# A change to a kernel

A Trainium2 kernel in raw Bass. Each change is traced through the code before it is run; then its result is given, and at the end why.

## The inputs

From the reference program:

~~~python
kernel_name = 'mk_adj_ffn_d1_adj_256_90e4c5'
~~~

The reference program's inputs, by name, type and shape:

~~~text
x: float32 [4096, 256]
adj: float32 [4096, 4096]
L0_gnn_W: float32 [256, 256]
L0_gnn_a: float32 [512]
L0_ffn_Wr: float32 [256, 8]
L0_ffn_br: float32 [8]
L0_ffn_ln_g: float32 [8, 256]
L0_ffn_ln_b: float32 [8, 256]
L0_ffn_W1: float32 [8, 256, 1024]
L0_ffn_b1: float32 [8, 1024]
L0_ffn_W2: float32 [8, 1024, 256]
L0_ffn_b2: float32 [8, 256]
~~~

## The kernel

This version passes the check below. Parts that the changes do not touch are left out, as marked.

~~~python
from contextlib import ExitStack
import concourse.bass as bass
from concourse import mybir
ALU = mybir.AluOpType
ACT = mybir.ActivationFunctionType
F32 = mybir.dt.float32
F16 = mybir.dt.float16
BF16 = mybir.dt.bfloat16
U32 = mybir.dt.uint32
I32 = mybir.dt.int32
P = 128
SLOPE = 0.2
LN_EPS = 1e-5
MASKED = 1.0e15
LOSCALE = 1024.0
DUMP = 256
PSCALE = 1024.0
def build(nc, x, adj, gnn_w, gnn_a, w_r, b_r, ln_g, ln_b, w1, b1, w2, b2, out):
    N, D = x.shape
    E = w_r.shape[1]
    HID = w1.shape[2]
    T = N // P
    KD = D // P
    HC = HID // P
    G = 4
    GJ = T // G
    GW = GJ * P
    HALF = N // 2
    S = 2
    R = S * P
    REGION = N + R
    ROW = D + 4
    RING = 4
    CHUNKS = 4
    CW = KD * HID // 2
    GS = G - 1
    TS = GS * GJ
    XC = 8
    TC = T // XC
    FT = 2 * N // R + E - 1
    assert D == 256 and HID == 1024 and E == 8 and CW == 1024 and T % 4 == 0 and FT % 2 == 1
    rows_dram = nc.dram_tensor("rows_dram", [E * REGION, ROW], F32, kind="Internal").ap()
    wsplit_dram = nc.dram_tensor("wsplit_dram", [E * CHUNKS, P, 2 * CW], F16, kind="Internal").ap()
# ... lines 44 to 48 left out
    with ExitStack() as ctx:
        def sb(name, shape, dt, stack=ctx):
            return stack.enter_context(nc.sbuf_tensor(name, shape, dt))
        def sem(name):
            return ctx.enter_context(nc.semaphore(name))
        def row_like(buffer, start, width):
            return buffer[:, start:start + width]
        tp = [ctx.enter_context(nc.psum_tensor(f"tp{u}", [P, GW], F32)) for u in range(2)]
        acc = [ctx.enter_context(nc.psum_tensor(f"acc{u}", [P, 2 * D], F32)) for u in range(2)]
        xt_ps = ctx.enter_context(nc.psum_tensor("xt_ps", [P, 512], F32))
        rt_ps = ctx.enter_context(nc.psum_tensor("rt_ps", [P, 512], F32))
# ... lines 60 to 70 left out
        front = ExitStack()
# ... lines 72 to 75 left out
        sc = [sb(f"sc{u}", [P, N], F32, front) for u in range(2)]
        wh = sb("wh", [P, TS, 2, D], F16, front)
        wh32 = sb("wh32", [P, GJ, D], F32, front)
        pt_hi = [sb(f"pt_hi{g}", [P, GW], F16, front) for g in range(GS)]
        pt_lo = [sb(f"pt_lo{g}", [P, GW], F16, front) for g in range(GS)]
        pt32 = sb("pt32", [P, GW], F32, front)
        x_late = sb("x_late", [P, N], F32, front)
        wsp = [sb(f"wsp{u}", [P, 2 * CW], F16, front) for u in range(2)]
        xn = [sb(f"xn{u}", [P, D], F32, front) for u in range(2)]
        xnt = [sb(f"xnt{u}", [P, D], F32, front) for u in range(2)]
        rows = [sb(f"rows{r}", [P, ROW], F32, front) for r in range(RING)]
        w_r_sb = sb("w_r_sb", [P, KD, E], F32, front)
        b_r_rep = sb("b_r_rep", [P, E], F32, front)
        s_col8 = sb("s_col8", [P, T], F32, front)
# ... lines 90 to 105 left out
        first = sb("first", [P, 1], F32, front)
# ... lines 107 to 116 left out
        posb = sb("posb", [P, E], F32, front)
        junk = [sb(f"junk{k}", [P, E], F32, front) for k in range(2)]
        slotf = sb("slotf", [P, 2], F32, front)
        slot = [sb(f"slot{r}", [P, 2], U32, front) for r in range(RING)]
        x_early = row_like(sc[0], 0, N).rearrange("p (t d) -> p t d", d=D)
        x_rest = row_like(x_late, 0, N).rearrange("p (t d) -> p t d", d=D)
        wf = [row_like(x_late, u * CW, CW) for u in range(2)]
        wcat = row_like(sc[1], 0, KD * (D + 2)).rearrange("p (k n) -> p k n", k=KD)
        a_rep = row_like(sc[1], 1024, 2 * D).rearrange("p (k n) -> p k n", k=2)
        wa_rep = row_like(sc[1], 1536, KD * P).rearrange("p (k n) -> p k n", k=KD)
        bst = row_like(sc[1], 2048, T * 6).rearrange("p (t n) -> p t n", t=T)
        mean, var, rstd, s_col, gap = (row_like(sc[1], 2560 + T * k, T) for k in range(5))
        xn4 = [xn[0], xn[1], row_like(sc[1], 1792, D), row_like(sc[1], 2264, D)]
        wjunk = [row_like(sc[1], 3072 + k * 2 * D, 2 * D) for k in range(KD)]
        zrow = sb("zrow", [P, S * ROW], F32, front)
        tb = sb("tb", [1, 3 * E * FT], F32, front)
# ... lines 133 to 135 left out
        ffn_stack = ExitStack()
        w_sb = sb("w_sb", [P, E * CHUNKS * 2 * CW], F16, ffn_stack)
        w_blocks = w_sb[:, :].rearrange("p (b z n) -> p b z n", z=2, n=CW)
        b2_rep = sb("b2_rep", [P, E * D], F32, ffn_stack)
        xs = [sb(f"xs{u}", [P, S, ROW], F32, ffn_stack) for u in range(2)]
# ... lines 141 to 148 left out
        dump = sb("dump", [P, S], F32, ffn_stack)
# ... lines 150 to 158 left out
        s_wp = sem("w_chunk_rest_done")
        s_ve = sem("ln_var_eps_step")
        s_du = sem("dump_rows_done")
# ... lines 162 to 193 left out
        s_lo = sem("p_lo_done")
# ... lines 195 to 206 left out
        s_pos = sem("positions_done")
        s_slot = sem("slots_done")
        s_top2 = sem("router_step")
        s_next = sem("next_rows_step")
        s_sc = [sem(f"rows_scattered{r}") for r in range(RING)]
        s_xr = [sem(f"x_tile_loaded{r}") for r in range(RING)]
        s_wf = [sem(f"w_chunk_loaded{u}") for u in range(2)]
        s_wc = [sem(f"w_chunk_hi_loaded{u}") for u in range(2)]
        s_wsp = sem("w_chunk_split")
        s_wst = [sem(f"w_chunk_stored{u}") for u in range(2)]
        s_tab = sem("table_done")
        s_tail_in = sem("tail_rows_done")
        s_tail = sem("tails_zeroed")
        s_ge = sem("gate_exp_done")
        s_we = [sem(f"w_expert_back{e}") for e in range(E)]
        s_wr = sem("w_ready_in_order")
# ... lines 223 to 239 left out
        def chain(eng, sem_, base):
            n = [0]
            def link(ins):
                n[0] += 1
                ins.then_inc(sem_, 1)
                eng.wait_ge(sem_, base + n[0])
            return link, n
        X1 = 4
        TOP = 4
        YI = S + 1
        YA = 2 * S
        def apart(eng):
            eng.sem_inc(s_apart, 1)
        def within(i, first, last):
            return not isinstance(i, int) or first <= i <= last
        TO = T // 2
        def chunks(chunk):
            for c in range(XC + 1):
                chunk(c, c * TC)
        def steps(eng, body, ahead):
            for i in range(RING):
                body(i, i % RING)
            with eng.Fori(1, T // RING - 1) as o:
                for r in range(RING):
                    body(RING * o + r, r)
            for i in range(T - RING, T + ahead):
                body(i, i % RING)
        def x_tile(i):
            return x_early[:, i, :] if i < T // 2 else x_rest[:, i - T // 2, :]
        @block.sync
        def _(sp):
            for c in range(XC):
                dst = x_early if c < XC // 2 else x_rest
                at = (c % (XC // 2)) * TC
                sp.dma_start(dst[:, at:at + TC, :], x_view[:, c * TC:(c + 1) * TC, :]).then_inc(s_x[c], 16)
                if c == 0:
                    sp.dma_start(wcat[:, :, 0:D], gnn_w.rearrange("(k p) n -> p k n", p=P)).then_inc(s_par, 16)
                    sp.dma_start(a_rep[:, :, :],
                                 gnn_a.rearrange("(o k d) -> o k d", o=1, k=2).broadcast_to([P, 2, D])).then_inc(s_par, 16)
            def load_adj(i, h):
                sp.dma_start(adj_sb[:, h * HALF:(h + 1) * HALF], adj_tiles[i, :, h * HALF:(h + 1) * HALF]).then_inc(s_adj[h], 16)
            def load_w(e, q):
                src = w1_view[e, q] if q < 2 else w2_view[e, q - 2]
                dst = wf[q % 2]
                if q >= 2:
                    dst = dst.rearrange("p (c d) -> p c d", d=D)
                sp.dma_start(dst, src).then_inc(s_wf[q % 2], 16)
            def store_w(e, q):
                sp.wait_ge(s_wsp, CHUNKS * e + q + 1)
                sp.dma_start(wsplit_dram[CHUNKS * e + q], wsp[q % 2][:, :]).then_inc(s_wst[q % 2], 16)
            load_adj(0, 0)
            load_adj(0, 1)
            with nc.allow_non_contiguous_dma(reason="one column for each partition"):
                sp.dma_start(g_cols[:, :, :], ln_g.rearrange("e (k p) -> p e k", p=P)).then_inc(s_par2, 16)
                sp.dma_start(b_cols[:, :, :], ln_b.rearrange("e (k p) -> p e k", p=P)).then_inc(s_par2, 16)
                sp.dma_start(b1_cols[:, :, :], b1.rearrange("e (c p) -> p e c", p=P)).then_inc(s_par2, 16)
            sp.dma_start(w_r_sb[:, :, :], w_r.rearrange("(k p) e -> p k e", p=P)).then_inc(s_par2, 16)
            sp.dma_start(b_r_rep[:, :], b_r.rearrange("(o e) -> o e", o=1).broadcast_to([P, E])).then_inc(s_par2, 16)
            def store_x1(n, r):
                sp.wait_ge(s_x1, X1 * n + 3)
                sp.dma_start(out_view[:, bass.ds(n, 1), :].rearrange("p a d -> p (a d)"), x1[r][:, :]).then_inc(s_out, 16)
            def load_x1(n, r, first):
                if not first:
                    sp.wait_ge(s_row, n - RING + 1)
                    apart(sp)
                    sp.wait_ge(s_out, 16 * (n - RING + 2))
                    apart(sp)
                sp.dma_start(x1[r][:, :], x_view[:, bass.ds(n, 1), :].rearrange("p a d -> p (a d)")).then_inc(s_xr[r], 16)
            def tile_step(e, first=False, last=False):
                for q in range(CHUNKS):
                    i = CHUNKS * e + q
                    if not first:
                        store_x1(i - RING, q)
                    for h in range(2):
                        if not (last and q == CHUNKS - 1):
                            sp.wait_ge(s_mk[h], i + 1)
                            load_adj(i + 1, h)
                    if not (first and q < 2):
                        sp.wait_ge(s_wsp, i - 1)
                    load_w(e, q)
                    if q >= 1:
                        store_w(e, q - 1)
                    elif not first:
                        store_w(e - 1, CHUNKS - 1)
                    load_x1(i, q, first)
            sp.wait_ge(s_pc, 8)
            sp.dma_start(out[N:N + R, :].rearrange("(s p) d -> p s d", p=P),
                         zrow[:, 0:S * D].rearrange("p (s d) -> p s d", s=S)).then_inc(s_out, 16)
            sp.wait_ge(s_xnt_ps, T)
            tile_step(0, first=True)
            with sp.Fori(1, E - 1) as e:
                tile_step(e)
            tile_step(E - 1, last=True)
            store_w(E - 1, CHUNKS - 1)
            for u in range(2):
                sp.wait_ge(s_wst[u], 16 * E * CHUNKS // 2)
            def load_chunk(j):
                sp.dma_start(w_sb[:, j * 2 * CW:(j + 1) * 2 * CW], wsplit_dram[j]).then_inc(s_we[j // CHUNKS], 16)
            for h in range(2):
                sp.wait_ge(s_mk[h], T)
            for q in range(CHUNKS):
                load_chunk(q)
            for n in range(T - RING, T):
                store_x1(n, n % RING)
            sp.wait_ge(s_tail_in, 1)
            for k in range(0, E, 2):
                row = sp.value_load(tail_row[0:1, k:k + 1], min_val=0, max_val=E * REGION - R)
                sp.dma_start(rows_dram[bass.ds(row, R), :].rearrange("(s p) d -> p s d", p=P),
# ... lines 348 to 359 left out
            for e in range(E):
                if e + 1 < E:
                    for q in range(CHUNKS):
                        load_chunk(CHUNKS * (e + 1) + q)
                sp.wait_ge(s_we[e], 16 * CHUNKS)
                sp.sem_inc(s_wr, CHUNKS)
            sp.wait_ge(s_ysc, 16 * S * FT)
        @block.gpsimd
        def _(pool):
# ... lines 369 to 397 left out
            def diagonal(n, u):
                for h in range(2):
                    pool.wait_ge(s_mk[h], n + 1)
                diag = bias_sb[u][:, bass.ds(n * P, P)]
                pool.tensor_tensor(diag, diag, off_diag[:, :], ALU.mult).then_inc(s_dg, 1)
            def cast_w(e, q):
                if not (isinstance(e, int) and e == 0 and q < 2):
                    pool.wait_ge(s_wst[q % 2], 16 * (2 * e + q // 2))
                    apart(pool)
                src = w1_view[e, q] if q < 2 else w2_view[e, q - 2]
                dst = wsp[q % 2][:, 0:CW]
                if q >= 2:
                    dst = dst.rearrange("p (c d) -> p c d", d=D)
                pool.dma_start(dst, src).then_inc(s_wc[q % 2], 16)
            def split_w(e, q):
                i = CHUNKS * e + q
                u = q % 2
                pool.wait_ge(s_lo, GS * i + 2)
                pool.wait_ge(s_wf[u], 16 * (2 * e + q // 2 + 1))
                pool.wait_ge(s_wc[u], 16 * (2 * e + q // 2 + 1))
                pool.tensor_tensor(wf[u], wf[u], wsp[u][:, 0:CW], ALU.subtract).then_inc(s_wp, 1)
                pool.wait_ge(s_wp, i + 1)
                apart(pool)
                pool.tensor_scalar(wsp[u][:, CW:2 * CW], wf[u], LOSCALE, 0.0, ALU.mult, ALU.add).then_inc(s_wsp, 1)
            def row_scales(n, u):
                pool.wait_ge(s_mv1, n + 1)
                apart(pool)
                pool.tensor_scalar(va[u][:, 0:1], mv1[:, 1:2], 1.0 + LN_EPS, LN_EPS * LN_EPS, ALU.mult, ALU.add).then_inc(s_ve, 1)
                pool.tensor_scalar(va[u][:, 1:2], mv1[:, 1:2], 1.0, LN_EPS, ALU.mult, ALU.add).then_inc(s_ve, 1)
                if within(n, 2, T):
                    pool.wait_ge(s_lg_used, n - 1)
                pool.wait_ge(s_ve, 2 * n + 2)
                apart(pool)
                pool.tensor_tensor(rs[u][:, :], va[u][:, :], half_neg[:, 0:2], ALU.pow).then_inc(s_r1, 1)
                pool.wait_ge(s_r1, n + 1)
                apart(pool)
                pool.tensor_scalar(g2[u][:, :], va[u][:, 0:1], rs[u][:, 0:1], rs[u][:, 1:2], ALU.mult, ALU.mult).then_inc(s_g2, 1)
            def gates(n, u, r):
                pool.wait_ge(s_ge, n + 1)
                pool.wait_ge(s_top2, TOP * n + 3)
                apart(pool)
                pool.tensor_scalar(both[:, :], exp_gap[u][:, :], 1.0, 1.0, ALU.mult, ALU.add).then_inc(s_gt, 1)
                pool.tensor_copy(rows[r][:, D:D + 1], dest[:, bass.ds(n, 1)]).then_inc(s_meta, 1)
                pool.wait_ge(s_gt, 4 * n + 1)
                apart(pool)
                pool.tensor_tensor(first[:, :], both[:, :], neg_one[:, :], ALU.pow).then_inc(s_gt, 1)
                pool.tensor_scalar(rows[r][:, D + 3:D + 4], idxf[u][:, 0:1], 1.0, 1.0, ALU.mult, ALU.add).then_inc(s_meta, 1)
                pool.wait_ge(s_gt, 4 * n + 2)
                pool.tensor_tensor(rows[r][:, D + 1:D + 2], exp_gap[u][:, :], first[:, :], ALU.mult).then_inc(s_gt, 1)
                pool.wait_ge(s_gt, 4 * n + 3)
                pool.tensor_tensor(rows[r][:, D + 2:D + 3], first[:, :], rows[r][:, D + 1:D + 2], ALU.subtract).then_inc(s_gt, 1)
            def scatter_rows(n, u, r):
                pool.wait_ge(s_slot, n + 1)
                pool.wait_ge(s_meta, 2 * n + 2)
                pool.wait_ge(s_gt, 4 * n + 4)
                apart(pool)
                for k in range(2):
                    pool.indirect_dma_start(
                        out=rows_dram[:, :], out_offset=bass.IndirectOffsetOnAxis(ap=slot[r][:, k:k + 1], axis=0),
                        in_=rows[r][:, :], in_offset=None).then_inc(s_sc[r], 16)
            def step(e, q):
                i = CHUNKS * e + q
                u = q % 2
                if within(i, 0, T - 2):
                    cast_w(e + (q + 1) // CHUNKS, (q + 1) % CHUNKS)
                if within(i, 3, T + 2):
                    gates(i - 3, 1 - u, (q + 1) % RING)
                    scatter_rows(i - 3, 1 - u, (q + 1) % RING)
                if within(i, 0, T - 1):
                    split_w(e, q)
                if within(i, 0, T - 3):
                    diagonal(i + 2, u)
                if within(i, 1, T):
                    row_scales(i - 1, 1 - u)
            cast_w(0, 0)
            diagonal(0, 0)
            diagonal(1, 1)
            for q in range(CHUNKS):
                step(0, q)
            with pool.Fori(1, E - 1) as e:
                for q in range(CHUNKS):
                    step(e, q)
            for i in range(T - CHUNKS, T + 3):
                step(i // CHUNKS, i % CHUNKS)
            for r in range(RING):
                pool.wait_ge(s_sc[r], 32 * T // RING)
            pool.wait_ge(s_av, G * T)
            pool.wait_ge(s_tab, 1)
            pool.iota(dump[:, :], [[P, S]], base=N, channel_multiplier=1,
                      allow_small_or_imprecise_dtypes=True).then_inc(s_du, 1)
            pool.wait_ge(s_du, 1)
            def index(o, u):
                t = 2 * o + u
                e = pool.value_load(table_e[0:1, bass.ds(t, 1)], min_val=0, max_val=E - 1)
                pool.wait_ge(s_xs[u], 16 * (o + 1))
                if within(t, 1, FT):
                    pool.wait_ge(s_yi, YI * t)
                apart(pool)
                for s in range(S):
                    pool.tensor_scalar(dz[:, s:s + 1], xs[u][:, s, D + 3:D + 4], 0.0, dump[:, s:s + 1], ALU.is_equal,
# ... lines 498 to 514 left out
            def scatter_y(t, u):
                pool.wait_ge(s_yi, YI * t + YI)
                pool.wait_ge(s_y, t + 1)
                apart(pool)
                for s in range(S):
                    pool.indirect_dma_start(
                        out=out[:, :], out_offset=bass.IndirectOffsetOnAxis(ap=yidx[u][:, s:s + 1], axis=0),
                        in_=y_sb[:, s, :], in_offset=None, compute_op=ALU.add).then_inc(s_ysc, 16)
# ... lines 523 to 535 left out
        def _(pe):
            pe.wait_ge(s_pc, 8)
            def project_t(i, k4):
                u = k4 % 2
                pe.wait_ge(s_xn, i + 1)
                if within(i, 2, T):
                    pe.wait_ge(s_xnt, i - 1)
                for k in range(KD):
                    m = pe.transpose(tp[u][:, k * P:(k + 1) * P], xn4[k4][:, k * P:(k + 1) * P], ident[:, :])
                m.then_inc(s_xnt_ps, 1)
            def project(i, u):
                pe.wait_ge(s_xnt, i + 1)
                if within(i, 2, T):
                    pe.wait_ge(s_whl, i - 1)
                    pe.wait_ge(s_tr, 2 * i - 2)
                for k in range(KD):
                    pe.matmul(tp[u][:, 512:512 + D + 2], xnt[u][:, k * P:(k + 1) * P], wcat[:, k, :],
                              start=(k == 0), stop=(k == KD - 1))
                for k in range(KD):
                    m = pe.matmul(acc[u][:, 0:P], wa_rep[:, k, :], xnt[u][:, k * P:(k + 1) * P],
                                  start=(k == 0), stop=(k == KD - 1))
                m.then_inc(s_wh, 1)
            def first_steps(c, start):
                for k in range(min(TC, T + 2 - start)):
                    first_step(start + k, k)
            def first_step(i, k):
                u = k % 2
                if within(i, 0, T - 1):
                    project_t(i, k)
                if isinstance(i, int) and i == 1:
                    pe.wait_ge(s_wa, 1)
                if within(i, 1, T):
                    project(i - 1, 1 - u)
            chunks(first_steps)
            def p_transpose(i, u, g):
                if g % 2 == 0:
                    pe.wait_ge(s_e[g // 2], i + 1)
                if g == 1:
                    if within(i, 1, T):
                        pe.wait_ge(s_hi, G * i)
                elif g > 1 or within(i, 1, T):
                    pe.wait_ge(s_lo, GS * i + max(g - 1, 0))
                for c in range(GJ):
                    m = pe.transpose(tp[g % 2][:, c * P:(c + 1) * P], sc[u][:, (GJ * g + c) * P:(GJ * g + c + 1) * P], ident[:, :])
                m.then_inc(s_t, 1)
            def av(i, u, g):
                o = acc[u][:, 0:D]
                if g < GS:
                    pe.wait_ge(s_lo, GS * i + g + 1)
                else:
                    pe.wait_ge(s_hi, G * i + G)
# ... lines 587 to 598 left out
            def router_t(i, r):
                pe.wait_ge(s_row, i + 1)
                for k in range(KD):
                    m = pe.transpose(xt_ps[:, k * P:(k + 1) * P], rows[r][:, k * P:(k + 1) * P], ident[:, :])
                m.then_inc(s_xlp, 1)
            def router_mm(i):
                pe.wait_ge(s_xlt, i + 1)
                if within(i, 1, T):
                    pe.wait_ge(s_slot, i)
                for k in range(KD):
                    m = pe.matmul(rt_ps[:, 0:E], xnt[0][:, k * P:(k + 1) * P], w_r_sb[:, k, :], start=(k == 0), stop=(k == KD - 1))
                m.then_inc(s_lg, 1)
            def router_pos(i):
                pe.wait_ge(s_oh, i + 1)
                pe.matmul(rt_ps[:, 16:16 + E], tri[:, :], oh[:, :], start=True, stop=True)
                pe.matmul(rt_ps[:, 32:32 + E], ones[:, :], oh[:, :], start=True, stop=True).then_inc(s_pos, 1)
# ... lines 615 to 637 left out
            def ffn_t(o, u):
                pe.wait_ge(s_xs[u], 16 * (o + 1))
                if within(2 * o + u, 1, FT):
                    pe.wait_ge(s_xg, 2 * o + u)
                for k in range(KD):
                    for s in range(S):
                        m = pe.transpose(xt_ps[:, k * R + s * P:k * R + (s + 1) * P], xs[u][:, s, k * P:(k + 1) * P], ident[:, :])
                m.then_inc(s_xtp, 1)
            def expert_of(t):
                return pe.value_load(table_e[0:1, bass.ds(t, 1)], min_val=0, max_val=E - 1)
            def up(t):
                e = expert_of(t)
                pe.wait_ge(s_wr, e * CHUNKS + CHUNKS)
                pe.wait_ge(s_xh, t + 1)
                for c in range(HC):
# ... lines 653 to 686 left out
            def pair(o):
                up(2 * o + 1)
                ffn_t(o + 1, 0)
                down(2 * o, 0)
                up(2 * o + 2)
                ffn_t(o + 1, 1)
                down(2 * o + 1, 1)
# ... lines 694 to 703 left out
        def _(act):
            def mask(n, u, h):
                act.wait_ge(s_adj[h], 16 * (n + 1))
                if within(n, 2, T):
                    act.wait_ge(s_b, n - 1)
                cols = slice(h * HALF, (h + 1) * HALF)
                act.activation(bias_sb[u][:, cols], adj_sb[:, cols], ACT.Relu, bias=big[:, 0:1], scale=-3.0e38).then_inc(s_mk[h], 1)
            def first_steps(c, start):
                if XC - 2 <= c < XC:
                    mask(0, 0, c - XC + 2)
                for k in range(min(TC, T + 2 - start)):
                    first_step(start + k, k % 2)
            def first_step(i, u):
                if within(i, 0, T - 1):
                    act.wait_ge(s_xnt_ps, i + 1)
                    if within(i, 2, T):
                        act.wait_ge(s_wh, i - 1)
                    act.activation(xnt[u][:, :], tp[u][:, 0:D], ACT.Copy).then_inc(s_xnt, 1)
                if within(i, 1, T):
                    n, v = i - 1, 1 - u
                    act.wait_ge(s_wh, n + 1)
                    dst = wh32[:, n - TS, :] if n >= TS else wh[:, n, 0, :]
                    act.activation(dst, tp[v][:, 512:512 + D], ACT.Copy).then_inc(s_whh, 1)
                    act.activation(t_row[:, n * P:(n + 1) * P], acc[v][:, 0:P], ACT.Copy, scale=-1.0).then_inc(s_tr, 1)
                    act.activation(t2_row[:, n * P:(n + 1) * P], acc[v][:, 0:P], ACT.Copy, scale=-SLOPE).then_inc(s_tr, 1)
            act.wait_ge(s_ds, 1)
            act.activation(early[:, :], big[:, :], ACT.Copy)
            chunks(first_steps)
            def exps(n, u, h):
                if h == 0:
                    act.wait_ge(s_b, n + 1)
                cols = slice(h * HALF, (h + 1) * HALF)
                act.activation(sc[u][:, cols], sc[u][:, cols], ACT.Exp, bias=mn[u][:, 0:1], scale=-1.0,
                               accum_out=rsum[u][:, h:h + 1]).then_inc(s_e[h], 1)
            def p_hi(i, g):
                act.wait_ge(s_t, G * i + g + 1)
                if within(i, 1, T):
                    act.wait_ge(s_av, G * i + g - 3)
                dst = pt_hi[g] if g < GS else pt32
                act.activation(dst[:, :], tp[g % 2][:, :], ACT.Copy, scale=PSCALE).then_inc(s_hi, 1)
            def gate_exp(n, u):
                act.wait_ge(s_top, n + 1)
                if within(n, 2, T):
                    act.wait_ge(s_gt, 4 * n - 4)
                act.activation(exp_gap[u][:, :], gap_l[u][:, :], ACT.Exp).then_inc(s_ge, 1)
            def router(n):
                act.wait_ge(s_xlp, n + 1)
                act.activation(xnt[0][:, :], xt_ps[:, 0:D], ACT.Copy).then_inc(s_xlt, 1)
            def attend(i, r):
                u = r % 2
                now = within(i, 0, T - 1)
                ahead = within(i, 0, T - 3)
                if now:
                    p_hi(i, 0)
                    p_hi(i, 1)
# ... lines 759 to 761 left out
                if within(i, 2, T + 1):
                    router(i - 2)
                if now:
                    p_hi(i, 2)
                if within(i, 0, T - 2):
                    exps(i + 1, 1 - u, 0)
                if now:
                    p_hi(i, 3)
                if within(i, 0, T - 2):
                    exps(i + 1, 1 - u, 1)
                if within(i, 2, T + 1):
                    gate_exp(i - 2, u)
            mask(1, 1, 0)
            mask(1, 1, 1)
            exps(0, 0, 0)
            exps(0, 0, 1)
            steps(act, attend, 2)
            act.wait_ge(s_tail_in, 1)
            for k in range(1, E, 2):
# ... lines 781 to 783 left out
            def load_x(o, u):
                if within(o, 1, FT):
                    act.wait_ge(s_yi, YI * (2 * o + u - 1))
                row = act.value_load(table_row[0:1, bass.ds(2 * o + u, 1)], min_val=0, max_val=E * REGION - R)
                act.dma_start(xs[u][:, :, :], rows_dram[bass.ds(row, R), :].rearrange("(s p) d -> p s d", p=P)).then_inc(s_xs[u], 16)
            def expert_of(t):
                return act.value_load(table_e[0:1, bass.ds(t, 1)], min_val=0, max_val=E - 1)
            def scaled(t):
                e = expert_of(t)
                act.wait_ge(s_xtp, t + 1)
                if within(t, 1, FT):
                    act.wait_ge(s_xh, t)
                for k in range(KD):
                    ins = act.activation(xg[:, k * R:(k + 1) * R], xt_ps[:, k * R:(k + 1) * R], ACT.Identity,
                                         bias=b_cols[:, bass.ds(e, 1), k], scale=g_cols[:, bass.ds(e, 1), k])
                ins.then_inc(s_xg, 1)
            def gelu(t):
                e = expert_of(t)
                for c in range(HC):
                    if c % (HC // 2) == 0:
                        act.wait_ge(s_g1, 2 * t + 1 + c // (HC // 2))
                        if c == 0 and within(t, 1, FT):
                            act.wait_ge(s_hh, t)
                    ins = act.activation(hf[:, c * R:(c + 1) * R], tp[c // 4][:, (c % 4) * R:(c % 4 + 1) * R], ACT.Gelu,
                                         bias=b1_cols[:, bass.ds(e, 1), c])
                    if c % (HC // 2) == HC // 2 - 1:
                        ins.then_inc(s_ge1, 1)
            act.wait_ge(s_tab, 1)
            for r in range(RING):
                act.wait_ge(s_sc[r], 32 * T // RING)
            act.wait_ge(s_tail, 16 * E)
            act.wait_ge(s_av, G * T)
            load_x(0, 0)
            load_x(0, 1)
            scaled(0)
            def pair(o, first=False, last=False):
                scaled(2 * o + 1)
                if first:
                    load_x(o + 1, 0)
                gelu(2 * o)
                if not first:
                    load_x(o + 1, 0)
                scaled(2 * o + 2)
                gelu(2 * o + 1)
                if not last:
                    load_x(o + 1, 1)
            pair(0, first=True)
# ... lines 831 to 835 left out
        def _(dve):
            link, n = chain(dve, s_ds, 0)
            link(dve.memset(big[:, :], MASKED))
            def project_a():
                dve.wait_ge(s_par, 16 * 2)
                dve.wait_ge(s_pc, 8)
                for k in range(KD):
                    for h in range(2):
                        ins = dve.tensor_tensor_reduce(wjunk[k][:, h * D:(h + 1) * D], wcat[:, k, 0:D], a_rep[:, h, :], 1.0, 0.0,
                                                       ALU.mult, ALU.add, wcat[:, k, D + h:D + h + 1])
                link(ins)
                for k in range(KD):
                    ins = dve.tensor_scalar(wa_rep[:, k, :], ones[:, :], wcat[:, k, D + 1:D + 2], None, ALU.mult)
                ins.then_inc(s_wa, 1)
            def stats(i):
                dve.bn_stats(bst[:, i, :], x_tile(i)).then_inc(s_st, 1)
# ... lines 852 to 865 left out
            def normalise(i, k):
                if within(i, TC, T):
                    dve.wait_ge(s_xnt_ps, i - TC + 1)
                dve.tensor_scalar(xn4[k][:, :], x_tile(i), mean[:, i:i + 1], rstd[:, i:i + 1],
                                  ALU.subtract, ALU.mult).then_inc(s_xn, 1)
            def first_steps(c, start):
                more = c + 1 < XC
# ... lines 873 to 884 left out
            def first_step(i, k):
                if within(i, 0, T - 3):
                    normalise(i + 2, (k + 2) % TC)
                if within(i, 2, T + 1):
                    n, u = i - 2, k % 2
                    dve.wait_ge(s_whh, n + 1)
                    ins = dve.tensor_copy(s_col[:, n:n + 1], tp[u][:, 512 + D:512 + D + 1])
                    if n < TS:
                        ins = dve.tensor_tensor(wh[:, n, 1, :], tp[u][:, 512:512 + D], wh[:, n, 0, :], ALU.subtract)
                    ins.then_inc(s_whl, 1)
# ... lines 895 to 914 left out
            def scores(n, u, h):
                if within(n, 2, T):
                    dve.wait_ge(s_t, G * (n - 2) + 2 * h + 2)
                cols = slice(h * HALF, (h + 1) * HALF)
                dve.scalar_tensor_tensor(out=sc[u][:, cols], in0=t_row[:, cols], scalar=s_col8[:, bass.ds(n, 1)],
                                         in1=t2_row[:, cols], op0=ALU.add, op1=ALU.min).then_inc(s_c, 1)
            def masked(n, u):
                dve.wait_ge(s_c, 2 * n + 2)
                dve.wait_ge(s_dg, n + 1)
                apart(dve)
                dve.tensor_tensor_reduce(sc[u][:, :], sc[u][:, :], bias_sb[u][:, :], 1.0, 3.0e38,
                                         ALU.add, ALU.min, mn[u][:, 0:1]).then_inc(s_b, 1)
            def p_lo(i, g):
                dve.wait_ge(s_hi, G * i + g + 1)
                dve.scalar_tensor_tensor(out=pt_lo[g][:, :], in0=tp[g % 2][:, :], scalar=PSCALE, in1=pt_hi[g][:, :],
                                         op0=ALU.mult, op1=ALU.subtract).then_inc(s_lo, 1)
            def row_sum(n, u):
                dve.wait_ge(s_e[1], n + 1)
                dve.tensor_scalar(rinv[:, 0:1], rsum[u][:, 0:1], rsum[u][:, 1:2], PSCALE, ALU.add, ALU.mult).then_inc(s_x1, 1)
            def row_reciprocal(n):
                dve.wait_ge(s_x1, X1 * n + 1)
                dve.reciprocal(rinv[:, 1:2], rinv[:, 0:1]).then_inc(s_x1, 1)
            def add_attention(n, u, r, o):
                dve.wait_ge(s_av, G * n + G)
                dve.wait_ge(s_x1, X1 * n + 2)
                dve.wait_ge(s_xr[r], 16 * (o + 1))
                apart(dve)
                dve.scalar_tensor_tensor(out=x1[r][:, :], in0=acc[u][:, 0:D], scalar=rinv[:, 1:2], in1=x1[r][:, :],
                                         op0=ALU.mult, op1=ALU.add).then_inc(s_x1, 1)
            def stats1(n, r):
                dve.wait_ge(s_x1, X1 * n + 3)
                apart(dve)
                dve.bn_stats(bs1[:, :], x1[r][:, :]).then_inc(s_x1, 1)
            def moments1(n):
                dve.wait_ge(s_x1, X1 * n + 4)
                if within(n, 1, T):
                    dve.wait_ge(s_ve, 2 * n)
                apart(dve)
                dve.bn_aggr(mv1[:, :], bs1[:, :]).then_inc(s_mv1, 1)
            def normalise1(n, u, r, o):
                dve.wait_ge(s_r1, n + 1)
                dve.wait_ge(s_mv1, n + 1)
                if within(n, RING, T):
                    dve.wait_ge(s_sc[r], 32 * o)
                apart(dve)
                dve.tensor_scalar(rows[r][:, 0:D], x1[r][:, :], mv1[:, 0:1], rs[u][:, 0:1], ALU.subtract,
                                  ALU.mult).then_inc(s_row, 1)
            def logits(n, u):
                dve.wait_ge(s_lg, n + 1)
                dve.wait_ge(s_g2, n + 1)
                apart(dve)
                dve.scalar_tensor_tensor(out=lg[:, :], in0=rt_ps[:, 0:E], scalar=g2[u][:, 0:1], in1=b_r_rep[:, :],
                                         op0=ALU.mult, op1=ALU.add).then_inc(s_lg_used, 1)
            def largest(n):
                dve.wait_ge(s_lg_used, n + 1)
                apart(dve)
                dve.max(top8[:, :], lg[:, :]).then_inc(s_top2, 1)
            def experts(n):
                dve.wait_ge(s_top2, TOP * n + 1)
                apart(dve)
                dve.max_index(idx8[:, :], top8[:, :], lg[:, :]).then_inc(s_top2, 1)
            def keep_top(n, u):
                dve.tensor_tensor(gap_l[u][:, :], top8[:, 1:2], top8[:, 0:1], ALU.subtract).then_inc(s_top, 1)
                if within(n, 2, T):
                    dve.wait_ge(s_meta, 2 * n - 2)
                dve.wait_ge(s_top2, TOP * n + 2)
                apart(dve)
                dve.tensor_copy(idxf[u][:, :], idx8[:, 0:2]).then_inc(s_top2, 1)
            def one_hots(n, u):
                dve.wait_ge(s_top2, TOP * n + 3)
                dve.tensor_scalar(oh1[:, :], iota_e[:, :], idxf[u][:, 0:1], None, ALU.is_equal)
                dve.tensor_scalar(oh2[:, :], iota_e[:, :], idxf[u][:, 1:2], None, ALU.is_equal).then_inc(s_top2, 1)
            def both_hots(n):
                dve.wait_ge(s_top2, TOP * n + 4)
                dve.tensor_tensor(oh[:, :], oh1[:, :], oh2[:, :], ALU.add).then_inc(s_oh, 1)
            def positions(n):
                dve.wait_ge(s_pos, n + 1)
                dve.tensor_tensor(posb[:, :], rt_ps[:, 16:16 + E], count[:, :], ALU.add).then_inc(s_next, 1)
            def choose_rows(n):
                dve.wait_ge(s_next, 2 * n + 1)
                dve.tensor_tensor(count[:, :], rt_ps[:, 32:32 + E], count[:, :], ALU.add)
                dve.tensor_tensor_reduce(junk[0][:, :], oh1[:, :], posb[:, :], 1.0, 0.0, ALU.mult, ALU.add, slotf[:, 0:1])
                dve.tensor_tensor_reduce(junk[1][:, :], oh2[:, :], posb[:, :], 1.0, 0.0, ALU.mult, ALU.add,
                                         slotf[:, 1:2]).then_inc(s_next, 1)
            def keep_rows(n, r):
                dve.wait_ge(s_next, 2 * n + 2)
                dve.tensor_copy(slot[r][:, :], slotf[:, :]).then_inc(s_slot, 1)
            def attend(i, r, o):
# ... lines 1003 to 1023 left out
                if behind:
                    add_attention(i - 1, v, back, back_o)
                if router:
                    logits(i - 2, u)
                if behind:
                    stats1(i - 1, back)
                if router:
                    largest(i - 2)
                if behind:
                    moments1(i - 1)
                if router:
                    experts(i - 2)
                if now:
                    p_lo(i, 2)
                if router:
                    keep_top(i - 2, u)
                if within(i, 0, T - 3):
                    scores(i + 2, u, 0)
                if router:
                    one_hots(i - 2, u)
                if behind:
                    normalise1(i - 1, v, back, back_o)
                if router:
                    both_hots(i - 2)
                if within(i, 0, T - 3):
                    scores(i + 2, u, 1)
            for h in range(2):
                scores(0, 0, h)
            masked(0, 0)
            for h in range(2):
# ... lines 1054 to 1083 left out
            link(dve.tensor_tensor(past, past, ended[:, E - 1, :], ALU.mult))
            link(dve.tensor_tensor(row, row, past, ALU.add))
            dve.wait_ge(s_te, 1)
            dve.tensor_copy(table_row[0:1, :], row).then_inc(s_tab, 1)
            for r in range(RING):
                dve.wait_ge(s_sc[r], 32 * T // RING)
            def split_x(t):
                dve.wait_ge(s_xg, t + 1)
                if within(t, 1, FT):
                    dve.wait_ge(s_g1, 2 * t)
                dve.tensor_copy(x_hi[:, :], xg[:, :]).then_inc(s_xc, 1)
                dve.tensor_scalar(x_down[:, :], xg[:, :], 1.0 / LOSCALE, None, ALU.mult).then_inc(s_xc, 1)
                dve.wait_ge(s_xc, 2 * t + 2)
                dve.tensor_tensor(x_lo[:, :], xg[:, :], x_hi[:, :], ALU.subtract).then_inc(s_xh, 1)
            def split_h(t, u):
                dve.wait_ge(s_ge1, 2 * t + 2)
                if within(t, 2, FT):
                    dve.wait_ge(s_down, t - 1)
                dve.tensor_copy(h_hi[u][:, :], hf[:, :]).then_inc(s_hc, 1)
                dve.wait_ge(s_hc, t + 1)
                dve.tensor_tensor(h_lo[u][:, :], hf[:, :], h_hi[u][:, :], ALU.subtract).then_inc(s_hh, 1)
            def result(t, u):
                e = dve.value_load(table_e[0:1, bass.ds(t, 1)], min_val=0, max_val=E - 1)
# ... lines 1107 to 1124 left out
            def pair(t):
                split_x(t + 1)
                split_h(t, 1)
                result(t - 1, 0)
                split_x(t + 2)
                split_h(t + 1, 0)
                result(t, 1)
# ... lines 1132 to 1140 left out
_INS = ["x", "adj", "L0_gnn_W", "L0_gnn_a", "L0_ffn_Wr", "L0_ffn_br", "L0_ffn_ln_g", "L0_ffn_ln_b",
        "L0_ffn_W1", "L0_ffn_b1", "L0_ffn_W2", "L0_ffn_b2"]
def kernel(**inputs):
# ... lines 1144 to 1149 left out
    for name in _INS:
        a = _np.ascontiguousarray(inputs[name])
        arrays[f"in_{name}"] = a
        args.append(nc.dram_tensor(f"in_{name}", a.shape, _mybir.dt.from_np(a.dtype), kind="ExternalInput").ap())
    n, d = inputs["x"].shape
    args.append(nc.dram_tensor("out_0", (n + DUMP, d), _mybir.dt.float32, kind="ExternalOutput").ap())
# ... lines 1156 to 1159 left out
~~~

## The check

Each version is built for the chip and then run in the instruction-level simulator with its race detector on. The run must end, and the outputs must be finite and agree with the reference within bounds. A version can fail by a data race, a semaphore race, a deadlock, NaN or inf, wrong values, a read of memory that it has not written, or a refusal by the build. The simulator fills memory that was never written with NaN and refuses most reads of bytes that still belong to an earlier tile.

## Change 1, to the kernel above

~~~diff
--- before.py
+++ after.py
@@ -80,7 +80,7 @@
         pt_lo = [sb(f"pt_lo{g}", [P, GW], F16, front) for g in range(GS)]
         pt32 = sb("pt32", [P, GW], F32, front)
         x_late = sb("x_late", [P, N], F32, front)
-        wsp = [sb(f"wsp{u}", [P, 2 * CW], F16, front) for u in range(2)]
+        wsp = [sb(f"wsp{q}", [P, 2 * CW], F16, front) for q in range(CHUNKS)]
         xn = [sb(f"xn{u}", [P, D], F32, front) for u in range(2)]
         xnt = [sb(f"xnt{u}", [P, D], F32, front) for u in range(2)]
         rows = [sb(f"rows{r}", [P, ROW], F32, front) for r in range(RING)]
@@ -120,7 +120,7 @@
         slot = [sb(f"slot{r}", [P, 2], U32, front) for r in range(RING)]
         x_early = row_like(sc[0], 0, N).rearrange("p (t d) -> p t d", d=D)
         x_rest = row_like(x_late, 0, N).rearrange("p (t d) -> p t d", d=D)
-        wf = [row_like(x_late, u * CW, CW) for u in range(2)]
+        wf = [row_like(x_late, q * CW, CW) for q in range(CHUNKS)]
         wcat = row_like(sc[1], 0, KD * (D + 2)).rearrange("p (k n) -> p k n", k=KD)
         a_rep = row_like(sc[1], 1024, 2 * D).rearrange("p (k n) -> p k n", k=2)
         wa_rep = row_like(sc[1], 1536, KD * P).rearrange("p (k n) -> p k n", k=KD)
@@ -210,10 +210,10 @@
         s_next = sem("next_rows_step")
         s_sc = [sem(f"rows_scattered{r}") for r in range(RING)]
         s_xr = [sem(f"x_tile_loaded{r}") for r in range(RING)]
-        s_wf = [sem(f"w_chunk_loaded{u}") for u in range(2)]
-        s_wc = [sem(f"w_chunk_hi_loaded{u}") for u in range(2)]
+        s_wf = [sem(f"w_chunk_loaded{q}") for q in range(CHUNKS)]
+        s_wc = [sem(f"w_chunk_hi_loaded{q}") for q in range(CHUNKS)]
         s_wsp = sem("w_chunk_split")
-        s_wst = [sem(f"w_chunk_stored{u}") for u in range(2)]
+        s_wst = [sem(f"w_chunk_stored{q}") for q in range(CHUNKS)]
         s_tab = sem("table_done")
         s_tail_in = sem("tail_rows_done")
         s_tail = sem("tails_zeroed")
@@ -280,13 +280,13 @@
                 sp.dma_start(adj_sb[:, h * HALF:(h + 1) * HALF], adj_tiles[i, :, h * HALF:(h + 1) * HALF]).then_inc(s_adj[h], 16)
             def load_w(e, q):
                 src = w1_view[e, q] if q < 2 else w2_view[e, q - 2]
-                dst = wf[q % 2]
+                dst = wf[q]
                 if q >= 2:
                     dst = dst.rearrange("p (c d) -> p c d", d=D)
-                sp.dma_start(dst, src).then_inc(s_wf[q % 2], 16)
+                sp.dma_start(dst, src).then_inc(s_wf[q], 16)
             def store_w(e, q):
                 sp.wait_ge(s_wsp, CHUNKS * e + q + 1)
-                sp.dma_start(wsplit_dram[CHUNKS * e + q], wsp[q % 2][:, :]).then_inc(s_wst[q % 2], 16)
+                sp.dma_start(wsplit_dram[CHUNKS * e + q], wsp[q][:, :]).then_inc(s_wst[q], 16)
             load_adj(0, 0)
             load_adj(0, 1)
             with nc.allow_non_contiguous_dma(reason="one column for each partition"):
@@ -314,13 +314,9 @@
                         if not (last and q == CHUNKS - 1):
                             sp.wait_ge(s_mk[h], i + 1)
                             load_adj(i + 1, h)
-                    if not (first and q < 2):
-                        sp.wait_ge(s_wsp, i - 1)
+                    if not first:
+                        store_w(e - 1, q)
                     load_w(e, q)
-                    if q >= 1:
-                        store_w(e, q - 1)
-                    elif not first:
-                        store_w(e - 1, CHUNKS - 1)
                     load_x1(i, q, first)
             sp.wait_ge(s_pc, 8)
             sp.dma_start(out[N:N + R, :].rearrange("(s p) d -> p s d", p=P),
@@ -330,14 +326,14 @@
             with sp.Fori(1, E - 1) as e:
                 tile_step(e)
             tile_step(E - 1, last=True)
-            store_w(E - 1, CHUNKS - 1)
-            for u in range(2):
-                sp.wait_ge(s_wst[u], 16 * E * CHUNKS // 2)
+            for q in range(CHUNKS):
+                store_w(E - 1, q)
             def load_chunk(j):
                 sp.dma_start(w_sb[:, j * 2 * CW:(j + 1) * 2 * CW], wsplit_dram[j]).then_inc(s_we[j // CHUNKS], 16)
             for h in range(2):
                 sp.wait_ge(s_mk[h], T)
             for q in range(CHUNKS):
+                sp.wait_ge(s_wst[q], 16 * E)
                 load_chunk(q)
             for n in range(T - RING, T):
                 store_x1(n, n % RING)
@@ -401,24 +397,18 @@
                 diag = bias_sb[u][:, bass.ds(n * P, P)]
                 pool.tensor_tensor(diag, diag, off_diag[:, :], ALU.mult).then_inc(s_dg, 1)
             def cast_w(e, q):
-                if not (isinstance(e, int) and e == 0 and q < 2):
-                    pool.wait_ge(s_wst[q % 2], 16 * (2 * e + q // 2))
+                if not (isinstance(e, int) and e == 0):
+                    pool.wait_ge(s_wst[q], 16 * e)
                     apart(pool)
                 src = w1_view[e, q] if q < 2 else w2_view[e, q - 2]
-                dst = wsp[q % 2][:, 0:CW]
+                dst = wsp[q][:, 0:CW]
                 if q >= 2:
                     dst = dst.rearrange("p (c d) -> p c d", d=D)
-                pool.dma_start(dst, src).then_inc(s_wc[q % 2], 16)
-            def split_w(e, q):
-                i = CHUNKS * e + q
-                u = q % 2
-                pool.wait_ge(s_lo, GS * i + 2)
-                pool.wait_ge(s_wf[u], 16 * (2 * e + q // 2 + 1))
-                pool.wait_ge(s_wc[u], 16 * (2 * e + q // 2 + 1))
-                pool.tensor_tensor(wf[u], wf[u], wsp[u][:, 0:CW], ALU.subtract).then_inc(s_wp, 1)
-                pool.wait_ge(s_wp, i + 1)
-                apart(pool)
-                pool.tensor_scalar(wsp[u][:, CW:2 * CW], wf[u], LOSCALE, 0.0, ALU.mult, ALU.add).then_inc(s_wsp, 1)
+                pool.dma_start(dst, src).then_inc(s_wc[q], 16)
+            def w_rest(e, q):
+                pool.wait_ge(s_wf[q], 16 * e + 16)
+                pool.wait_ge(s_wc[q], 16 * e + 16)
+                pool.tensor_tensor(wf[q], wf[q], wsp[q][:, 0:CW], ALU.subtract).then_inc(s_wp, 1)
             def row_scales(n, u):
                 pool.wait_ge(s_mv1, n + 1)
                 apart(pool)
@@ -458,20 +448,22 @@
             def step(e, q):
                 i = CHUNKS * e + q
                 u = q % 2
-                if within(i, 0, T - 2):
-                    cast_w(e + (q + 1) // CHUNKS, (q + 1) % CHUNKS)
                 if within(i, 3, T + 2):
                     gates(i - 3, 1 - u, (q + 1) % RING)
                     scatter_rows(i - 3, 1 - u, (q + 1) % RING)
-                if within(i, 0, T - 1):
-                    split_w(e, q)
                 if within(i, 0, T - 3):
                     diagonal(i + 2, u)
                 if within(i, 1, T):
                     row_scales(i - 1, 1 - u)
+                if within(i, 0, T - 2):
+                    w_rest(e + (q + 1) // CHUNKS, (q + 1) % CHUNKS)
+                if within(i, 0, T - 3):
+                    cast_w(e + (q + 2) // CHUNKS, (q + 2) % CHUNKS)
             cast_w(0, 0)
+            cast_w(0, 1)
             diagonal(0, 0)
             diagonal(1, 1)
+            w_rest(0, 0)
             for q in range(CHUNKS):
                 step(0, q)
             with pool.Fori(1, E - 1) as e:
@@ -481,6 +473,8 @@
                 step(i // CHUNKS, i % CHUNKS)
             for r in range(RING):
                 pool.wait_ge(s_sc[r], 32 * T // RING)
+            for q in range(CHUNKS):
+                pool.wait_ge(s_wst[q], 16 * E)
             pool.wait_ge(s_av, G * T)
             pool.wait_ge(s_tab, 1)
             pool.iota(dump[:, :], [[P, S]], base=N, channel_multiplier=1,
@@ -746,6 +740,9 @@
                 if within(n, 2, T):
                     act.wait_ge(s_gt, 4 * n - 4)
                 act.activation(exp_gap[u][:, :], gap_l[u][:, :], ACT.Exp).then_inc(s_ge, 1)
+            def w_scaled(n, q):
+                act.wait_ge(s_wp, n + 1)
+                act.activation(wsp[q][:, CW:2 * CW], wf[q], ACT.Copy, scale=LOSCALE).then_inc(s_wsp, 1)
             def router(n):
                 act.wait_ge(s_xlp, n + 1)
                 act.activation(xnt[0][:, :], xt_ps[:, 0:D], ACT.Copy).then_inc(s_xlt, 1)
@@ -771,6 +768,8 @@
                     exps(i + 1, 1 - u, 1)
                 if within(i, 2, T + 1):
                     gate_exp(i - 2, u)
+                if now:
+                    w_scaled(i, r)
             mask(1, 1, 0)
             mask(1, 1, 1)
             exps(0, 0, 0)
@@ -811,6 +810,8 @@
             act.wait_ge(s_tab, 1)
             for r in range(RING):
                 act.wait_ge(s_sc[r], 32 * T // RING)
+            for q in range(CHUNKS):
+                act.wait_ge(s_wst[q], 16 * E)
             act.wait_ge(s_tail, 16 * E)
             act.wait_ge(s_av, G * T)
             load_x(0, 0)
@@ -1037,14 +1038,12 @@
                     p_lo(i, 2)
                 if router:
                     keep_top(i - 2, u)
+                    one_hots(i - 2, u)
+                    both_hots(i - 2)
                 if within(i, 0, T - 3):
                     scores(i + 2, u, 0)
-                if router:
-                    one_hots(i - 2, u)
                 if behind:
                     normalise1(i - 1, v, back, back_o)
-                if router:
-                    both_hots(i - 2)
                 if within(i, 0, T - 3):
                     scores(i + 2, u, 1)
             for h in range(2):
@@ -1087,6 +1086,8 @@
             dve.tensor_copy(table_row[0:1, :], row).then_inc(s_tab, 1)
             for r in range(RING):
                 dve.wait_ge(s_sc[r], 32 * T // RING)
+            for q in range(CHUNKS):
+                dve.wait_ge(s_wst[q], 16 * E)
             def split_x(t):
                 dve.wait_ge(s_xg, t + 1)
                 if within(t, 1, FT):
~~~

### Trace

1. Hunks in order.
 - `wsp`: 2 to 4 buffers of [P, 2048] F16, +8 KiB per partition.
 - `wf`: 4 views of `x_late`, at q*1024.
 - `s_wf`, `s_wc`, `s_wst`: 4 semaphores each, +6 in all.
 - `load_w`, `store_w`: index q instead of q % 2.
 - `tile_step`: `store_w(e - 1, q)` replaces the `s_wsp` wait and the store of the previous chunk.
 - SP tail: four stores, then `s_wst[q]` >= 16*E before `load_chunk`.
 - Pool: `cast_w` reindexed; `split_w` becomes `w_rest`; `step` is reordered; a final `s_wst` wait is added.
 - ACT: `w_scaled` ends `attend`, and `s_wst` waits come before `load_x`.
 - DVE: `one_hots` and `both_hots` follow `keep_top`; `s_wst` waits come before `split_x`.

2. Shapes. `tp` holds columns 512 to 770 and must fit PSUM beside `acc`, `xt_ps` and `rt_ps`; x is [4096, 256], which gives N = 4096, T = 32, GJ = 8, GW = 1024. E*CHUNKS = 32 = T. `wf[3]` covers columns 3072 to 4095 of `x_late`, which has exactly 4096. Nothing is out of bounds.

3. Space. `front` grows by 8192 bytes. Lines 72 to 75, 90 to 105, 107 to 116 and 133 to 135 are left out, so the total cannot be formed. The dtype of `bias_sb` is unseen, so the limit stays a small open risk. Six more semaphores are few against the 256 on the core, of which some are reserved.

4. Does `wf[2]` or `wf[3]` overwrite x tiles still being read? `x_rest` used all of `x_late`. SP runs `sp.wait_ge(s_xnt_ps, T)` before `tile_step(0)`. PE reaches that count only after waiting `s_xn` for all 32 tiles, so every `normalise` has read its tile. Closed by that wait.

5. One chunk's chain: the `cast_w` DMA raises `s_wc[q]` and the `load_w` DMA raises `s_wf[q]`. `w_rest` waits for both at 16*e+16, rewrites `wf[q]` and raises `s_wp` to i+1. ACT waits `s_wp` >= n+1, reads `wf[q]`, writes the upper half of `wsp[q]` and raises `s_wsp`. SP waits `s_wsp` >= 4e+q+1 and stores both halves. Each RAW edge has its wait. The old pool wait on `s_wp` belonged to the `tensor_scalar`, which moved to ACT with its own wait.

6. Reuse, chunk 4 (e=1, q=0). SP waits `s_wsp` >= 1, meaning `w_scaled(0)` has read `wf[0]`, then loads `wf[0]`. Pool's `cast_w(1, 0)` in step 2 waits `s_wst[0]` >= 16, so the store of chunk 0 has finished reading `wsp[0]`. ACT's upper-half write of chunk 4 follows that store through cast, `s_wc`, `w_rest` and `s_wp`. A middle chunk, 18 (e=4, q=2): `s_wst[2]` >= 64 means chunks 2, 6, 10 and 14 are stored. The last, chunk 31: `cast_w(7, 3)` in step 29 waits `s_wst[3]` >= 112, seven stores.

7. Could two DMAs in flight meet one wait? The Trainium skill warns of this for DMAs sharing a semaphore. Per q, the next load follows `s_wsp` of the previous chunk, which follows its `s_wf` wait; the next cast follows the store; the next store follows the next cast. One DMA is in flight on each. Closed.

8. Loop bounds. Before the loop: casts 0 and 1, rest 0. Step i: rest i+1 for i <= 30, cast i+2 for i <= 29. Rests run 0..31 and casts 0..31, once each. Steps 0 and 1 cast chunks 2 and 3 into fresh buffers, so skipping the wait for every e == 0 is right. Stores: e-1 in tile groups 1..7 plus four in the tail, 32 in all, 8 per semaphore, 128 = 16*E.

9. Deadlock: does `w_rest(0, 0)` block pool before something it needs? `load_w(0, 0)` needs `s_xnt_ps` at T and mask 0; both precede any later pool work. No cycle.

10. Steady state. Pool step i ends on the store of chunk i-2, at SP step i+2. SP needs mask i+2 for `load_adj(i+3)`, but `diagonal(i+2)` in that pool step already waited for that mask. It also needs `s_x1` of tile i-2 and `w_scaled(i-2)`, both of earlier turns. SP step i+1 before it needs `s_row` only to i-2. ACT's `w_scaled(i)` needs pool step i-1: `gates(i-4)`, `diagonal(i+1)`, `row_scales(i-2)`, and the load of chunk i. ACT has just passed `gate_exp(i-2)`, whose `s_top` comes after DVE's `moments1(i-1)`, so DVE is past what `row_scales(i-2)` needs. The mask call in `attend` is left out; `ahead` and `diagonal(i+2)` fit mask i+2 there. No cycle shows.

11. Removed `s_lo` wait: did it order anything else? `row_scales` rewrites `rs[u]` behind `s_lg_used` >= n-1, and `normalise1(n-2)` precedes `logits(n-2)` on DVE. `gates` rewrites row metadata behind `s_top2`, after `normalise1(n)` waited for `s_sc[r]`. `diagonal` waits `s_mk`. None relied on it.

12. DVE move. `one_hots` waits `s_top2` >= 4n+3 from `keep_top`, and `both_hots` waits 4n+4. The skipped-over `scores` and `normalise1` wait on `s_t`, `s_r1`, `s_mv1` and `s_sc`, none concerning `oh`. The earlier PE read of `oh` is guarded by `positions` waiting `s_pos`; its call is in the left-out part of `attend`, ahead of the moved code. An earlier `router_pos` writes `rt_ps` only after `logits(n)` has read it, and `router_mm(n+1)` waits `s_slot`. No bank conflict.

13. Operand legality. ACT Copy with scale, F32 SBUF to F16 SBUF, is ordinary. The Trainium skill says copy is in every activation set, so no table is missed. The value is the same remainder times 1024, rounded once. GpSimd touches SBUF only, and the casting DMA stays on GpSimd.

14. FFN buffers may take over `x_late` and `wsp` addresses. Late readers are now ACT (`wf`) and the store DMAs (`wsp`). ACT, DVE and pool each wait all four `s_wst` at 128 before FFN work, which implies every `w_scaled` and store. SP waits the same while loading; the first four of its loads need only chunks 0..3, stored long before, and all four waits precede chunk 4.

15. Forecast: no fault found. The riskiest new access is ACT's write of `wsp[q][:, CW:2 * CW]` against the previous store, closed by `pool.wait_ge(s_wst[q], 16 * e)` through `s_wp`. What remains is unseen space and left-out calls. A pass is expected.

Verdict before the run: it passes the check (chance of passing: 87 in 100).

### Result

The version passed the check.

## Why change 1 passed

A near version failed with a data race:

~~~text
RaceCondition: Single-core race (core 0)
WRITE(dump) without proper synchronization with prior op READ(wsp2) that updates w_chunk_stored2 to 128, but this WRITE only waited on w_chunk_stored2 >= 112. The prior op is SDMA packets on HWDGE queue of SP (qSPDynamicHW) engines 0,1,2,3,4,5,6,7,8,9,10,11,12,13,14,15 (#202 on engine 0).
Prior Instruction I-358 :  SP DMACopy wait:S[w_chunk_split]>=31 out=[dt.float16@wsplit_dram_set+7864320:[[2048, 128], [1, 2048]]] in=[dt.float16@wsp2_set:[[2048, 128], [1, 2048]]] queue=qSPDynamicHW mode=Copy oob_is_err=True cce_op=AluOpType.bypass single_packet=False ant_dge_precooked=True  update:S[w_chunk_stored2]+=16
[cut]
~~~

From that version to this one:

~~~diff
--- before.py
+++ after.py
@@ -474,4 +474,6 @@
             for r in range(RING):
                 pool.wait_ge(s_sc[r], 32 * T // RING)
+            for q in range(CHUNKS):
+                pool.wait_ge(s_wst[q], 16 * E)
             pool.wait_ge(s_av, G * T)
             pool.wait_ge(s_tab, 1)
@@ -809,4 +811,6 @@
             for r in range(RING):
                 act.wait_ge(s_sc[r], 32 * T // RING)
+            for q in range(CHUNKS):
+                act.wait_ge(s_wst[q], 16 * E)
             act.wait_ge(s_tail, 16 * E)
             act.wait_ge(s_av, G * T)
@@ -1083,4 +1087,6 @@
             for r in range(RING):
                 dve.wait_ge(s_sc[r], 32 * T // RING)
+            for q in range(CHUNKS):
+                dve.wait_ge(s_wst[q], 16 * E)
             def split_x(t):
                 dve.wait_ge(s_xg, t + 1)
~~~

The place most exposed is the handover of the early buffers' bytes to the later phase. `wsp[q]` lies in `front`, `dump` in `ffn_stack`, and the near version's message shows Pool's write of `dump` meeting the SP store's read of `wsp2`. That store waits `w_chunk_split` >= 31, so it is chunk 30 (e=7, q=2), and it takes `s_wst[2]` to 128. Pool's last wait on that semaphore was in `cast_w(7, 2)`: 16*7 = 112, seven stores. Nothing else ordered Pool behind the eighth.

The added Pool lines, `for q in range(CHUNKS): pool.wait_ge(s_wst[q], 16 * E)`, ask for 128 on each semaphore before `pool.iota(dump[:, :]`. The rule comes from the message; the DMA page agrees that only the full completion count shows that a transfer is done.

The same waits were added on ACT and DVE; a run without only those was not run. The kernel before the change has no such Pool wait either; likely the older layout, 8 KiB smaller in `front`, kept `dump` clear of `wsp`, but the addresses are not printed.

Inside the loop, `pool.wait_ge(s_wst[q], 16 * e)` guards the reuse of `wsp[q]`, `s_wp` orders the split between Pool and ACT, and `s_wsp` orders SP's store after ACT.

The trace in hindsight. Step 14 decided it: it raised the reuse of `wsp` addresses and closed it with the waits at 128, which the near version's message confirms for Pool. Step 15 named the in-loop write of `wsp[q]` as riskiest, while the near version broke at the handover. For SP, step 14 argued only the source, "need only chunks 0..3"; where `w_sb` lands over the early buffers was left untested. Steps 10 and 12 lean on left-out parts of `attend` (the mask call, the `positions` call), and step 3 left the space total open. The pass settles that the build fits and that no deadlock or race was reported in the simulator; it settles nothing about the chip.

To carry over. When a change adds staging buffers whose bytes a later phase may reuse, check each engine that first writes there for a wait on the last DMA's full count: the wait of the last in-loop reuse stops one store short (112 against 128 here).
